# A change to a kernel

A Trainium2 kernel in raw Bass. Each change is traced through the code before it is run; then its result is given, and at the end why.

## The inputs

From the reference program:

~~~python
kernel_name = 'mk_xattn_ffn_d2_seqx_r4_1d46a8'
~~~

The reference program's inputs, by name, type and shape:

~~~text
x: float32 [2, 1024, 256]
ctx_1024: float32 [2, 77, 256]
fside_1x1xSxS2_0: float32 [1, 1, 1024, 77]
mask_BxSxS2_if1: int32 [2, 1024, 77]
L0_xattn_Wq: float32 [256, 256]
L0_xattn_Wk: float32 [256, 256]
L0_xattn_Wv: float32 [256, 256]
L0_xattn_Wo: float32 [256, 256]
L0_ffn_router_w: float32 [32, 256]
L0_ffn_router_bias: float32 [32]
L0_ffn_gate_w: float32 [32, 128, 256]
L0_ffn_up_w: float32 [32, 128, 256]
L0_ffn_down_w: float32 [32, 256, 128]
L0_ffn_sgate_w: float32 [512, 256]
L0_ffn_sup_w: float32 [512, 256]
L0_ffn_sdown_w: float32 [256, 512]
L1_xattn_Wq: float32 [256, 256]
L1_xattn_bq: float32 [256]
L1_xattn_Wk: float32 [256, 256]
L1_xattn_bk: float32 [256]
L1_xattn_Wv: float32 [256, 256]
L1_xattn_bv: float32 [256]
L1_xattn_Wo: float32 [256, 256]
L1_xattn_bo: float32 [256]
L1_ffn_gate_w: float32 [8, 256]
L1_ffn_gate_b: float32 [8]
L1_ffn_expert_bias: float32 [8]
L1_ffn_w1: float32 [8, 256, 1024]
L1_ffn_b1: float32 [8, 1024]
L1_ffn_w2: float32 [8, 1024, 256]
L1_ffn_b2: float32 [8, 256]
~~~

## The kernel

This version passes the check below. Parts that the changes do not touch are left out, as marked.

~~~python
from contextlib import ExitStack
import concourse.bass as bass
import numpy as np
from concourse import mybir
F32 = mybir.dt.float32
BF16 = mybir.dt.bfloat16
I32 = mybir.dt.int32
U32 = mybir.dt.uint32
ALU = mybir.AluOpType
ACT = mybir.ActivationFunctionType
AX = mybir.AxisListType
P = 128
B, S, D = 2, 1024, 256
S2 = 77
N = B * S
NT = N // P
# ... lines 17 to 20 left out
KC = D // P
H, DH = 16, 16
HG = 4
NG = H // HG
PC = (H * S2 + P - 1) // P
LASTROWS = H * S2 - (PC - 1) * P
VC = DH + 1
E0, TOPK, F0 = 32, 4, 128
FS = 512
# ... lines 30 to 34 left out
TILES0 = (N * TOPK - E0) // P + E0
# ... lines 36 to 45 left out
ND = 12
# ... lines 47 to 52 left out
def landed(i, n, per=1):
    return 16 * per * (i // n + 1)
def turns(tiles, v, n=4):
    return (tiles - v + n - 1) // n
def build(nc, A):
    ctx = ExitStack()
    with ctx:
# ... lines 60 to 81 left out
        U = sb("U", [P, UW])
# ... lines 83 to 88 left out
        sgu_w, o = cut(R2, o, (KC, 2 * FS))
        sdown_w, o = cut(R2, o, (FS // P, D))
# ... lines 91 to 151 left out
        hs = [None, None]
        o = temp_at
        hs[0], o = cut(U, o, (FS,))
        hs[1], o = cut(U, o, (FS,))
        th, o = cut(U, o, (FS,))
        hsT, o = cut(U, o, (FS // P, P))
# ... lines 158 to 176 left out
        ident = sb("ident", [P, P])
# ... lines 178 to 195 left out
        xT = sb("xT", [P, KC, P])
        xrT = sb("xrT", [P, KC, P])
# ... lines 198 to 230 left out
        hsd = [None, None]
        hsd[0], o = cut(R2, o, (FS,))
        hsd[1], o = cut(R2, o, (FS,))
        thd, o = cut(R2, o, (FS,))
        hsTd, o = cut(R2, o, (FS // P, P))
        rows_d = []
# ... lines 237 to 245 left out
        o = temp_at + 4 * FS
# ... lines 247 to 253 left out
        idx_all = sb("idx_all", [P, PLAN0], I32)
# ... lines 255 to 260 left out
        plan_e = sb("plan_e", [1, PLAN0], I32)
        y0 += [xr[0][:, :], xr[1][:, :]]
# ... lines 263 to 269 stand in the diff
        phases = [0]
        def phase_barrier(eng, k):
# ... lines 272 to 301 left out
        R0, R1S = RTL
        SH = Sems("sh", rows=4, gu_mm=2)
        EX = [Sems("ex0", gath=NXG, out=4), Sems("ex1", gath=4, gath3=2, out=4)]
        block = ctx.enter_context(nc.Block())
        place = [0]
        def steps(eng, step, first, lo, hi, last, unroll):
            assert lo % unroll == 0 and (hi - lo) % unroll == 0
            for t in range(first, lo):
                place[0] = t % unroll
                step(t)
            with eng.Fori(0, (hi - lo) // unroll) as k:
                for u in range(unroll):
                    place[0] = u
                    step(unroll * k + (lo + u))
# ... lines 316 to 319 left out
            return (place[0] + j) % n
        def attention_steps(step, last=NT + 2):
# ... lines 322 to 328 stand in the diff
            ahead = TOPK * (t + 6) if t < -1 else TOPK * 4 + (TOPK + 1) * (t + 2)
            return min(NT * TOPK, ahead, TOPK * (t + NYG + 4))
        def has(t, lo, hi):
            return lo <= t < hi
        def experts0_steps(eng, step):
            steps(eng, step, -6, 4, PLAN0 - 8, TILES0 - 1, 4)
        def experts1_steps(eng, step):
            steps(eng, step, -5, E1, PLAN1 - 8, TILES1 - 1, 4)
        def load_expert(eng, regs, i, v, ne):
            if isinstance(i, int) and i < E1 and ne == E1:
# ... lines 339 to 341 left out
        def expert1(eng, regs, i, v):
            return i if isinstance(i, int) and i < E1 else expert(eng, regs, v, E1)
        def expert(eng, regs, v, ne):
            return eng.snap(regs[v], min_val=0, max_val=ne - 1)
        def wait_apart(eng, sem, n):
            eng.wait_ge(sem, n)
            if not isinstance(n, int):
                eng.sem_inc(waited_apart, 1)
        def on(t, j, tiles=NT):
            return not isinstance(t, int) or 0 <= t + j < tiles
# ... lines 352 to 368 left out
        def _(sp):
# ... lines 370 to 383 left out
            sp.dma_start(sgu_w, A["sgu"]).then_inc(shared_in, 16)
            sp.dma_start(sdown_w, A["sdown"]).then_inc(shared_in, 16)
# ... lines 386 to 464 left out
        def _(pool):
# ... lines 466 to 520 left out
            pool.wait_ge(R0["idx_all"], 2)
# ... lines 522 to 524 left out
            def rows(i):
# ... lines 526 to 545 left out
        def _(act):
# ... lines 547 to 549 left out
            def kv(l):
                K = KV
                for b in range(B):
                    act.wait_ge(K["v_mm"], B * l + b + 1)
                    if l == 0:
                        act.activation(v_sb[0:S2, b, :], bank[2 + b][0:S2, 0:D], ACT.Copy).then_inc(K["v_sb"], 1)
            kv(0)
            def attention(l):
                T, TL = AT, ATL[l]
                def transposed(n, g):
                    act.wait_ge(T["pt_mm"], 3 * n + g + 1)
                    act.activation(pT[:, 4 * g:4 * g + 4, :].rearrange("p c n -> p (c n)"), bank[5 + g][:, :],
                                   ACT.Copy).then_inc(T["pt"], 1)
                def exps(t, n, g):
                    u = par(1)
                    act.wait_ge(T["mx"], 2 * n + 3 + g)
                    for h in range(8 * g, 8 * g + 8):
                        ins = act.activation(sc[u][:, h * S2:(h + 1) * S2], sc[u][:, h * S2:(h + 1) * S2],
                                             ACT.Exp, bias=mx[u][:, h:h + 1])
                    return ins
                def rows_to_route(n):
                    act.wait_ge(RT["xt_mm"], n)
                    act.activation(xrT[:, :, :].rearrange("p c n -> p (c n)"), bank[4][:, 0:D],
                                   ACT.Copy).then_inc(RT["xt"], 1)
                def step(t):
# ... lines 575 to 577 left out
                        transposed(n, 0)
                    if on(t, 2):
# ... lines 580 to 590 stand in the diff
                    if on(t, 0):
                        act.wait_ge(T["pt_mm"], 3 * n + 3)
# ... lines 593 to 598 stand in the diff
                            ins = act.activation(qT[:, :, :].rearrange("p c n -> p (c n)"), bank[4][:, 0:D],
                                                 ACT.Copy, scale=DH ** -0.5)
# ... lines 601 to 604 left out
                        ins.then_inc(T["q"], 1)
                    if l == 0 and on(t, 1):
# ... lines 607 to 612 stand in the diff
                        rows_to_route(n)
                    if on(t, 0):
                        act.wait_ge(T["ot_mm"], n + 1)
                        act.activation(oT[:, :, :].rearrange("p c n -> p (c n)"), bank[7][:, 0:D],
                                       ACT.Copy).then_inc(T["ot"], 1)
                    if l == 1 and on(t, -1):
                        rows_to_route(n)
                def step_and_shared(t):
# ... lines 621 to 629 stand in the diff
                T, n = AT, 2 * NT - 1
                act.wait_ge(T["pt_mm"], 3 * n + 2)
                act.activation(pT[:, 4:8, :].rearrange("p c n -> p (c n)"), bank[6][:, :], ACT.Copy).then_inc(T["pt"], 1)
                act.wait_ge(T["pt_mm"], 3 * n + 3)
                act.activation(pT[:, 8, :], bank[1][:, 0:P], ACT.Copy)
                act.activation(pT[0:LASTROWS, 9, :], bank[1][0:LASTROWS, P:2 * P], ACT.Copy).then_inc(T["pt"], 1)
                act.wait_ge(T["ot_mm"], n + 1)
                act.activation(oT[:, :, :].rearrange("p c n -> p (c n)"), bank[7][:, 0:D], ACT.Copy).then_inc(T["ot"], 1)
                for m in (n, n + 1):
                    act.wait_ge(RT["xt_mm"], m)
# ... lines 640 to 664 stand in the diff
                                   ACT.Copy).then_inc(X0["xt"], 1)
                if on(s, 1, TILES0):
                    act.wait_ge(X0["ht_mm"], s + 2)
                    act.activation(hT0[(u + 1) % 2], bank[4 + (u + 1) % 2][:, 0:P], ACT.Copy).then_inc(X0["ht"], 1)
                if on(s, 2, TILES0):
                    act.wait_ge(X0["h_mm"], s + 3)
                    need(act, X0["h"], s + 1)
                    act.activation(th0[u], bank[2 + u][:, 0:F0], ACT.Silu).then_inc(X0["th"], 1)
# ... lines 673 to 678 left out
            act.activation(list1, bank[0][:, 0:P], ACT.Copy).then_inc(R1S["listed"], 1)
            X1 = EX[1]
            def experts1(s):
                u = par(0)
                v = 1 - u
                if on(s, 2, TILES1):
                    act.wait_ge(X1["xt_mm"], s + 3)
                    need(act, X1["h_mm"], 2 * s + 2)
                    act.activation(xgT1[u].rearrange("p c n -> p (c n)"), bank[0][:, 0:D],
                                   ACT.Copy).then_inc(X1["xt"], 1)
# ... lines 689 to 701 left out
        def _(pe):
            def keep_busy(n, b=7):
                for _ in range(n):
                    pe.matmul(bank[b][:, :], ones16[:, :], ones16[:, 0:1].to_broadcast([P, 512]), start=True, stop=True)
# ... lines 706 to 708 left out
            def kv_v_mm(l):
                K, W = KV, attn_w[l]
                if l == 0:
                    pe.wait_ge(kv_w_in, 32)
                else:
                    pe.wait_ge(attn_in[1], 16 * 6)
                for b in range(B):
                    for c in range(KC):
                        mm = pe.matmul(kv_v[l][b], ctxT[:, c, b * S2:(b + 1) * S2], W["Wv"][:, c, :],
                                       start=(c == 0), stop=(c == KC - 1))
                    mm.then_inc(K["v_mm"], 1)
            def kv_k_mm(l):
                K, W = KV, attn_w[l]
                if l == 1:
                    pe.wait_ge(K["v_sb"], 2 * B)
                for m in range(KC):
                    for c in range(KC):
                        mm = pe.matmul(kv_k[l][m], W["Wk"][:, c, m * P:(m + 1) * P], ctxT[:, c, :],
                                       start=(c == 0), stop=(c == KC - 1))
                    mm.then_inc(K["k_mm"], 1)
# ... lines 729 to 731 left out
            def attention(l):
# ... lines 733 to 770 left out
                def weigh(t, n):
# ... lines 772 to 774 left out
                    for c in range(PC):
                        if c in (0, 4, 8):
                            pe.wait_ge(T["pt"], 3 * n + c // 4 + 1)
                        rows = P if c < PC - 1 else LASTROWS
# ... lines 779 to 795 left out
                def route_turned(v):
                    for c in range(KC):
                        mm = pe.transpose(bank[4][:, c * P:(c + 1) * P], xr[v][:, c * P:(c + 1) * P], ident[:, :])
                    mm.then_inc(RT["xt_mm"], 1)
# ... lines 800 to 804 left out
                def step0(t):
# ... lines 806 to 831 left out
                    if on(t, -1):
                        if t == NT:
                            shared(-1, 0, ND)
                        if t == NT - 1:
                            pe.wait_ge(T["copied"], 2 * NT)
                            keep_busy(4, 0)
# ... lines 838 to 840 left out
                        elif on(t, -2):
                            pe.wait_ge(RT["lg"], n - 1)
                        route_turned(par(-1))
                    if t == -1:
                        keep_busy(6)
                    if t == NT - 1:
                        shared(-2, 0, ND)
                    if on(t, 0):
                        output_turned(n)
                def step1(t):
# ... lines 851 to 855 left out
                    if on(t, 2):
                        if on(t, -2):
# ... lines 858 to 864 stand in the diff
                        pe.wait_ge(T["ot"], n)
                    if on(t, -3):
# ... lines 867 to 874 left out
                        project(n)
                    if on(t, 0):
# ... lines 877 to 888 stand in the diff
                    if on(t, 0):
                        output_turned(n)
                    if on(t, -1):
                        pe.wait_ge(RT["xn"], n)
                        if on(t, 2):
                            pe.wait_ge(T["q"], n + 3)
# ... lines 895 to 903 stand in the diff
            def last_tile1():
                T, TL, W, n = AT, ATL[1], attn_w[1], 2 * NT - 1
                u = (NT - 1) % 2
                def turned(c, dst):
                    rows = min(P, H * S2 - c * P)
                    return pe.transpose(dst[0:rows, :], sc[u][:, c * P:c * P + rows], ident[:, :])
                def pv(c):
                    rows = P if c < PC - 1 else LASTROWS
                    cols = 3 * VC if c < PC - 1 else 2 * VC
                    return pe.matmul(bank[7][:, HEAD0[c] * VC:HEAD0[c] * VC + cols], pT[0:rows, c, :],
                                     vbd[1][0:rows, batch(NT - 1, 0) * PC + c, 0:cols],
# ... lines 915 to 921 left out
                def logits(k, b):
                    pe.wait_ge(RT["xt"], NT + k + 1)
                    for c in range(KC):
                        mm = pe.matmul(bank[b][:, 0:E1], xrT[:, c, :], rw[1][:, c, :], start=(c == 0), stop=(c == KC - 1))
# ... lines 926 to 931 left out
                def rows_turned(k):
# ... lines 933 to 935 left out
                    mm.then_inc(RT["xt_mm"], 1)
# ... lines 937 to 950 left out
                pe.wait_ge(T["copied"], 2 * n + 3)
# ... lines 952 to 992 left out
            def ranks():
                dst = bank[7][:, :].rearrange("p (t e) -> p t e", t=NT)
                pe.wait_ge(RT["planned"], 1)
                pe.matmul(dst, tri[:, :], chosen[:, :, :], start=True, stop=True, skip_group_check=True)
                for t in range(NT - 1):
                    mm = pe.matmul(dst[:, t + 1:, :], ones16[:, :],
                                   chosen[:, t:t + 1, :].to_broadcast([P, NT - 1 - t, E0]),
                                   start=False, stop=True, skip_group_check=True)
                mm.then_inc(R0["rk_mm"], 1)
            def counts0():
                pe.wait_ge(R0["chosen"], NT)
                pe.wait_ge(AT["x"], NT)
                for t in range(NT):
                    mm = pe.matmul(bank[7][:, 0:E0], ones16[:, :], chosen[:, t, :], start=(t == 0),
                                   stop=(t == NT - 1))
                mm.then_inc(RT["c_mm"], 1)
            def plan_experts0():
                pe.wait_ge(RT["planned"], 7)
                pe.wait_ge(R0["chain"], 2)
                pe.transpose(bank[7][0:1, 0:PLAN0], tile_e[0:PLAN0, :], ident[0:PLAN0, 0:PLAN0]).then_inc(
                    RT["turned"], 1)
# ... lines 1014 to 1034 left out
                pe.wait_ge(R1S["pick"], 1)
                pe.matmul(bank[7][:, P:P + PLAN1], list1, pick1, start=True, stop=True).then_inc(R1S["picked"], 1)
# ... lines 1037 to 1072 stand in the diff
                if t == 3:
                    rows_of_tiles(0)
# ... lines 1075 to 1077 left out
                if has(t + 2, lo, hi):
                    pe.wait_ge(SH["rows"][(t + 2) % 4], landed(t + 2, 4))
# ... lines 1080 to 1096 stand in the diff
            X0 = EX[0]
            pe.wait_ge(experts0_in, 16 * NT)
            pe.wait_ge(R0["plan_e"], 1)
            pe_experts = [pe.alloc_register(f"pe_expert{i}") for i in range(8)]
            def experts0(s):
                u = s % 2
                v = 1 - u
                if on(s, 3, TILES0):
                    pe.wait_ge(X0["gath"][(s + 3) % NXG], landed(s + 3, NXG))
                    need(pe, X0["xt"], s + 2)
                    for c in range(KC):
                        mm = pe.transpose(bank[v][:, c * P:(c + 1) * P], xg0[(s + 3) % NXG][:, c * P:(c + 1) * P],
                                          ident[:, :])
                    mm.then_inc(X0["xt_mm"], 1)
                if on(s, 2, TILES0):
                    e = expert(pe, pe_experts, (s + 2) % 8, E0)
                    pe.wait_ge(X0["xt"], s + 3)
                    need(pe, X0["h"], s + 1)
# ... lines 1115 to 1118 left out
                    mm.then_inc(X0["h_mm"], 1)
                if on(s, 1, TILES0):
                    pe.wait_ge(X0["h"], s + 2)
                    need(pe, X0["ht"], s)
                    pe.transpose(bank[4 + v][:, 0:P], h0[v], ident[:, :]).then_inc(X0["ht_mm"], 1)
                if on(s, 0, TILES0):
                    e = expert(pe, pe_experts, s % 8, E0)
                    pe.wait_ge(X0["ht"], s + 1)
                    need(pe, X0["y"], s - 1)
                    pe.matmul(bank[6 + u][:, 0:D], hT0[u], down_w[:, bass.ds(e, 1), :].rearrange("p a n -> p (a n)"),
                              start=True, stop=True).then_inc(X0["dn_mm"], 1)
# ... lines 1130 to 1133 left out
            shared(ND - 1, 0, ND)
            for s in range(-2, TILES0):
# ... lines 1136 to 1143 stand in the diff
            X1 = EX[1]
            pe.wait_ge(w2_in, 16 * 4 * E1)
            def experts1(s):
                u = par(0)
                v = 1 - u
                if on(s, 2, TILES1):
                    pe.wait_ge(X1["gath"][par(2, 4)], landed(s + 2, 4))
                    need(pe, X1["xt"], s + 2)
                    for c in range(KC):
                        mm = pe.transpose(bank[0][:, c * P:(c + 1) * P], xg1[par(2, 4)][:, c * P:(c + 1) * P],
                                          ident[:, :])
                    mm.then_inc(X1["xt_mm"], 1)
                if on(s, 1, TILES1):
                    pe.wait_ge(X1["xt"], s + 2)
                    pe.wait_ge(w1_in[par(1)], landed(s + 1, 2) + 48)
                    need(pe, X1["h"], s)
                    need(pe, X1["ht"], s)
# ... lines 1161 to 1167 left out
                if on(s, 0, TILES1):
# ... lines 1169 to 1172 left out
                    for c in range(FC1):
                        if c == 0:
                            pe.wait_ge(X1["h"], s + 1)
                        if c == FC1 // 2:
                            pe.wait_ge(X1["ht"], s + 1)
# ... lines 1178 to 1180 left out
                    mm.then_inc(X1["dn_mm"], 1)
# ... lines 1182 to 1184 left out
        def _(dve):
# ... lines 1186 to 1193 left out
            def var_eps(R, n, u):
                dve.wait_ge(R["stats"], 2 * n + 2)
                dve.tensor_scalar(ve[:, u:u + 1], mv[:, u, 1:2], EPS, None, ALU.add).then_inc(R["ve"], 1)
            def layer_norm(R, dst, t, n, u):
                dve.wait_ge(R["rstd"], n + 1)
                dve.tensor_scalar(dst[:, :], x[:, bass.ds(t, 1), :].rearrange("p a n -> p (a n)"),
                                  mv[:, u, 0:1], rstd[:, u:u + 1], ALU.subtract, ALU.mult).then_inc(R["xn"], 1)
# ... lines 1201 to 1234 left out
            def chosen0(k):
# ... lines 1236 to 1243 left out
                dve.tensor_tensor(chosen[:, k, :], two[:, 0], two[:, 1], ALU.add).then_inc(R0["chosen"], 1)
            def attention(l):
# ... lines 1246 to 1248 left out
                if l == 1:
                    dve.wait_ge(bias_in[1], 16)
                    dve.wait_ge(route_in[1], 32)
                    dve.tensor_tensor(rb[1][:, 0, :], rb[1][:, 0, :], rb[1][:, 1, :], ALU.add).then_inc(
# ... lines 1253 to 1255 left out
                def combine(t, j):
                    u = t % NYG
                    xt_ = x[:, bass.ds(t, 1), :].rearrange("p a n -> p (a n)")
                    if j == 0:
                        dve.wait_ge(TL["gath"][u], landed(t, NYG, TOPK))
                    else:
                        dve.wait_ge(TL["summing"], 3 * t + j)
                    dve.scalar_tensor_tensor(
                        out=xt_, in0=yg[:, u * TOPK + j, :], scalar=wgt[:, bass.ds(t * TOPK + j, 1)],
                        in1=xt_, op0=ALU.mult, op1=ALU.add).then_inc(
                            TL["x_comb"] if j == TOPK - 1 else TL["summing"], 1)
                def maxima(n, u, g):
                    s3 = sc[u].rearrange("p (h k) -> p h k", h=H)
                    dve.wait_ge(T["copied"], 2 * n + g + 1)
                    dve.tensor_reduce(mx[u][:, 8 * g:8 * g + 8], s3[:, 8 * g:8 * g + 8, :], AX.X,
                                      ALU.max, negate=(l == 1)).then_inc(T["mx"], 1)
                def attended(t, n):
# ... lines 1273 to 1276 left out
                    dve.tensor_tensor(xt_, bank[7][:, 0:D], xt_, ALU.add).then_inc(T["x"], 1)
                def step(t):
# ... lines 1279 to 1281 left out
                    if l == 0 and isinstance(t, int) and t == -2:
# ... lines 1283 to 1286 left out
                    if l == 0 and isinstance(t, int) and t == -1:
                        values(0, 0, PC)
                    if l == 0 and isinstance(t, int) and t == 1:
                        values(0, PC, B * PC)
                    if l == 0 and isinstance(t, int) and t == FIRST - 4:
                        dve.wait_ge(x_rest_in, 16)
                    if l == 1 and on(t, -3):
                        dve.wait_ge(TL["rk_mm"], t - 2)
                        dve.wait_ge(T["wo_mm"], n)
                        dve.tensor_tensor(ohr1, bank[7][:, RK1:RK1 + E1], oh1[par(-3)], ALU.mult).then_inc(TL["ohr"], 1)
                    if on(t, -2):
                        dve.wait_ge(RT["lg_mm"], m)
                        if l == 1:
                            dve.wait_ge(T["wo_mm"], n)
                        got = bank[7][:, LG1:LG1 + E1] if l else bank[4][:, 0:E0]
# ... lines 1302 to 1308 stand in the diff
                        dve.max(m8[w][:, :], lg[:, 0:ne]).then_inc(RT["mx"], 1)
                    if l == 1 and on(t, -3):
                        dve.wait_ge(TL["ohr"], t - 2)
# ... lines 1312 to 1317 stand in the diff
                        wait_apart(dve, RT["mx"], m)
                        dve.max_index(i8[w][:, :], m8[w][:, :], lg[:, 0:ne]).then_inc(RT["ix"], 1)
                    if l == 1 and on(t, 3):
                        combine(t + 3, 3)
# ... lines 1322 to 1335 left out
                    if l == 1 and on(t, -3):
                        dve.wait_ge(TL["rank"], t - 2)
                        dve.scalar_tensor_tensor(out=slot[:, bass.ds(t - 3, 1)], in0=ef[:, bass.ds(t - 3, 1)],
                                                 scalar=float(N), in1=rk[:, 0:1], op0=ALU.mult,
                                                 op1=ALU.add).then_inc(TL["slot"], 1)
# ... lines 1341 to 1357 left out
                    if on(t, 0):
# ... lines 1359 to 1362 left out
                        dve.tensor_tensor(o_sb[:, :].rearrange("p (h d) -> p h d", h=H), o3[:, :, 0:DH],
                                          rs[:, :].unsqueeze(2).to_broadcast([P, H, DH]),
                                          ALU.mult).then_inc(T["on"], 1)
                    if on(t, -1):
                        u = par(-1)
                        need(dve, RT["xt_mm"], n - 2)
                        need(dve, RT["saved"][u], 16 * ((n - 1) // 2))
                        layer_norm(RT, xr[u], t - 1, n - 1, 2 + u)
                    if l == 1 and on(t, -2):
                        dve.wait_ge(TL["chosen"], t - 1)
                        dve.tensor_tensor(before1[:, bass.ds((t - 1) * E1, E1)], before1[:, bass.ds((t - 2) * E1, E1)],
                                          oh1[w], ALU.add).then_inc(TL["before"], 1)
                    if on(t, 3):
# ... lines 1376 to 1381 stand in the diff
                            bt = bias[0][:, bass.ds(tile_in_batch(t, 2), 1), :]
                        else:
                            bt = bias[1][:, bass.ds(t + 2, 1), :]
                        s3 = sc[u].rearrange("p (h k) -> p h k", h=H)
                        for g in range(2):
                            dve.wait_ge(T["sc_mm"], 2 * n + 5 + g)
                            for a in range(2):
                                q = 2 * g + a
                                ins = dve.tensor_tensor(s3[:, HG * q:HG * q + HG, :],
                                                        bank[q][:, 0:HG * S2].rearrange("p (h k) -> p h k", h=HG),
# ... lines 1392 to 1412 stand in the diff
                def read_logits(k, b):
                    dve.wait_ge(RT["lg_mm"], NT + k + 1)
                    dve.tensor_tensor(lg[:, 0:E1], bank[b][:, 0:E1], rb[1][:, 0, :], ALU.add).then_inc(RT["lg"], 1)
                def read_rank(k, b):
                    dve.wait_ge(TL["rk_mm"], k + 1)
                    dve.tensor_tensor(ohr1, bank[b][:, RK:RK + E1], oh1[k % 2], ALU.mult).then_inc(TL["ohr"], 1)
# ... lines 1419 to 1421 left out
                def rank(k):
                    dve.wait_ge(TL["ohr"], k + 1)
                    dve.tensor_reduce(rk[:, 0:1], ohr1, AX.X, ALU.add).then_inc(TL["rank"], 1)
# ... lines 1425 to 1427 left out
                def slot_of(k):
                    dve.wait_ge(TL["rank"], k + 1)
                    dve.scalar_tensor_tensor(out=slot[:, k:k + 1], in0=ef[:, k:k + 1], scalar=float(N), in1=rk[:, 0:1],
                                             op0=ALU.mult, op1=ALU.add).then_inc(TL["slot"], 1)
# ... lines 1432 to 1438 left out
                def counted(k):
                    dve.wait_ge(TL["chosen"], k + 1)
                    dve.tensor_tensor(before1[:, (k + 1) * E1:(k + 2) * E1], before1[:, k * E1:(k + 1) * E1],
                                      oh1[k % 2], ALU.add).then_inc(TL["before"], 1)
                def attended(k):
                    dve.wait_ge(T["wo_mm"], NT + k + 1)
                    dve.wait_ge(TL["x_bias"], k + 1)
                    dve.tensor_tensor(x[:, k, :], bank[2][:, 0:D], x[:, k, :], ALU.add).then_inc(T["x"], 1)
                def normed(k):
                    dve.wait_ge(RT["xt_mm"], NT + k - 1)
# ... lines 1449 to 1453 left out
                dve.tensor_copy(pT[:, 0:4, :].rearrange("p c n -> p (c n)"), bank[5][:, :]).then_inc(T["copied"], 1)
# ... lines 1455 to 1465 left out
                dve.tensor_tensor(o_sb[:, :].rearrange("p (h d) -> p h d", h=H), o3[:, :, 0:DH],
                                  rs[:, :].unsqueeze(2).to_broadcast([P, H, DH]), ALU.mult).then_inc(T["on"], 1)
# ... lines 1468 to 1597 left out
            def rows0():
# ... lines 1599 to 1601 left out
                dve.tensor_tensor(idx_all[:, :], bank[7][:, 0:PLAN0], idx_tens[:, :], ALU.add).then_inc(
                    R0["idx_all"], 1)
            def split1(lo, hi, m):
# ... lines 1605 to 1608 left out
                dve.tensor_scalar(lo_i[:, lo:hi], slot[:, lo:hi], P - 1, None, ALU.bitwise_and).then_inc(split, 1)
                dve.wait_ge(split, m + 4)
                dve.tensor_copy(hi_f[:, lo:hi], hi_i[:, lo:hi]).then_inc(split, 1)
                dve.tensor_copy(lo_f[:, lo:hi], lo_i[:, lo:hi]).then_inc(split, 1)
# ... lines 1613 to 1620 left out
            def rows1():
                listed = bank[7][:, P:P + PLAN1]
                dve.wait_ge(R1S["picked"], 1)
                dve.tensor_scalar(idx_tens[:, 0:PLAN1], listed, 0.0, float(SKIP), ALU.is_equal,
                                  ALU.mult).then_inc(R1S["plan"], 1)
                plan = R1S["plan"]
                dve.wait_ge(plan, 4)
                dve.scalar_tensor_tensor(out=idx_all[:, 0:PLAN1], in0=listed, scalar=-1.0, in1=idx_tens[:, 0:PLAN1],
                                         op0=ALU.add, op1=ALU.add).then_inc(R0["idx_all"], 1)
# ... lines 1630 to 1634 left out
                dve.tensor_reduce(past1[0:1, :], passed1[0:1], AX.X, ALU.add).then_inc(plan, 1)
# ... lines 1636 to 1638 left out
            def weights():
                w3 = wgt[:, :].rearrange("p (t j) -> p t j", t=NT)
                dve.wait_ge(RTL[0]["exp"], 1)
                dve.tensor_reduce(es, w3, AX.X, ALU.add).then_inc(RTL[0]["weighing"], 1)
# ... lines 1643 to 1645 left out
                dve.tensor_tensor(w3, w3, er.unsqueeze(2).to_broadcast([P, NT, TOPK]), ALU.mult)
            def shared(t, lo, hi):
                if has(t, lo, hi):
                    dve.wait_ge(SH["dn_mm"], t + 1)
                    xt_ = x[:, bass.ds(t, 1), :].rearrange("p a n -> p (a n)")
# ... lines 1651 to 1661 stand in the diff
                    if t == 0:
                        plan0()
                    if t == 1:
                        places0()
                    if t == 2:
                        slots0()
                    if 3 <= t < 8:
                        tiles_of(3 * t - 8)
                    if t == 8:
                        rows0()
                shared(t, lo, hi)
                if lo == 0:
                    if t == 2:
                        tiles_of(0)
                    if 3 <= t < 8:
                        tiles_of(3 * t - 7)
                        tiles_of(3 * t - 6)
                    if t == ND - 2:
                        values_of_ctx1()
                    if t == ND - 1:
                        keys(1)
# ... lines 1683 to 1685 left out
            X0 = EX[0]
            def experts0(s):
                u = par(0)
                if isinstance(s, int) and s == 0:
                    dve.wait_ge(bias_in[1], 16)
                    dve.tensor_scalar(bias[1], bias[1].bitcast(I32), 0.0, MASKED, ALU.is_equal,
                                      ALU.mult).then_inc(KV["mask"], 1)
                if isinstance(s, int) and 0 <= s < 4:
                    values(1, s * B * PC // 4, (s + 1) * B * PC // 4)
                if on(s, 2, TILES0):
                    dve.wait_ge(X0["th"], s + 3)
                    dve.tensor_tensor(h0[u], th0[u], bank[2 + u][:, F0:2 * F0], ALU.mult).then_inc(X0["h"], 1)
                if on(s, 0, TILES0):
                    dve.wait_ge(X0["dn_mm"], s + 1)
                    need(dve, X0["out"][par(0, 4)], 16 * (s // 4))
                    dve.tensor_copy(y0[par(0, 4)], bank[6 + u][:, 0:D]).then_inc(X0["y"], 1)
# ... lines 1702 to 1790 left out
~~~

## The check

Each version is built for the chip and then run in the instruction-level simulator with its race detector on. The run must end, and the outputs must be finite and agree with the reference within bounds. A version can fail by a data race, a semaphore race, a deadlock, NaN or inf, wrong values, a read of memory that it has not written, or a refusal by the build. The simulator fills memory that was never written with NaN and refuses most reads of bytes that still belong to an earlier tile.

## Change 1, to the kernel above

~~~diff
--- before.py
+++ after.py
@@ -263,7 +263,8 @@
         xg1 += [xn[0][:, :], xn[1][:, :]]
         rows_in = [xn[0][:, :], xn[1][:, :], xr[0][:, :], xr[1][:, :]]
         bank = [ctx.enter_context(nc.psum_tensor(f"bank{i}", [P, 512], F32)) for i in range(8)]
-        rows_T = [(bank[6], bank[5])[t] if t < 2 else bank[4] if t < ND else bank[7] for t in range(NT)]
+        rows_T = [(bank[6], bank[5])[t] if t < 2 else bank[4] if t < ND else bank[1] if t == ND else bank[7]
+                  for t in range(NT)]
         kv_v = [[bank[2 + b][0:S2, 0:D] for b in range(B)], [bank[7][0:S2, b * D:(b + 1) * D] for b in range(B)]]
         kv_k = [[bank[m][:, 0:B * S2] for m in range(KC)], [bank[7][:, m * B * S2:(m + 1) * B * S2] for m in range(KC)]]
         phase_end = sem("phase_end")
@@ -322,7 +323,6 @@
             for t in range(-5, last + 1):
                 place[0] = t % 2
                 step(t)
-        LATE = {-5: (ND - 2, ND - 1, ND), -3: (ND + 1,), -2: (ND + 2,)}
         def rows_asked(t):
             if t < -5:
                 return 0
@@ -580,11 +580,9 @@
                         act.wait_ge(T["xt_mm"], n + 3)
                         act.activation(xT[:, :, :].rearrange("p c n -> p (c n)"), bank[4][:, 0:D],
                                        ACT.Copy).then_inc(T["xt"], 1)
-                    if l == 1 and t == -2:
-                        shared(NT - 1, ND, NT)
                     if on(t, 0):
                         transposed(n, 1)
-                    if l == 1 and on(t, 1):
+                    if l == 1 and on(t, 1) and t >= 0:
                         ins = exps(t, n, 0)
                         if t == NT - 2:
                             ins.then_inc(T["p"], 1)
@@ -593,6 +591,8 @@
                         act.activation(pT[:, 8, :], bank[5][:, 0:P], ACT.Copy)
                         act.activation(pT[0:LASTROWS, 9, :], bank[5][0:LASTROWS, P:2 * P],
                                        ACT.Copy).then_inc(T["pt"], 1)
+                    if l == 1 and t == -2:
+                        late_turned(ND + 2)
                     if on(t, 2):
                         act.wait_ge(T["q_mm"], n + 3)
                         if l == 0:
@@ -607,6 +607,10 @@
                         u = par(1)
                         act.wait_ge(T["sub"], n + 2)
                         act.activation(sc[u], sc[u], ACT.Exp).then_inc(T["p"], 1)
+                    if l == 1 and t == -1:
+                        late_gated(NT - 1)
+                        exps(t, n, 0)
+                        late_turned(NT - 1)
                     if l == 1 and on(t, 1):
                         exps(t, n, 1).then_inc(T["p"], 1)
                     if l == 0 and on(t, -1):
@@ -621,9 +625,14 @@
                     if l == 0 and t == NT:
                         shared(-2, 0, ND)
                         shared(-1, 0, ND)
-                    if l == 1 and t in LATE:
-                        for a in LATE[t]:
-                            shared(a, ND, NT)
+                    if l == 1 and t == -5:
+                        late_gated(ND)
+                        late_rows(ND + 1)
+                    if l == 1 and t in (-4, -3):
+                        a = ND + t + 4
+                        late_gated(a + 1)
+                        late_turned(a)
+                        late_rows(a + 2)
                     step(t)
                 attention_steps(step_and_shared, (NT + 2, NT - 2)[l])
             def last_tile1():
@@ -640,25 +649,38 @@
                     act.activation(xrT[:, :, :].rearrange("p c n -> p (c n)"), bank[4][:, 0:D],
                                    ACT.Copy).then_inc(RT["xt"], 1)
             def shared(t, lo, hi):
-                th_, hsT_, xT_ = (th, hsT, xT) if lo == 0 else (thd, hsTd, xrT)
                 if has(t + 1, lo, hi):
                     act.wait_ge(SH["gu_mm"][0], t + 2)
                     need(act, SH["h"], t + 1)
-                    act.activation(th_, bank[2 * ((t + 1) % 2)][:, :], ACT.Silu).then_inc(SH["th"], 1)
+                    act.activation(th, bank[2 * ((t + 1) % 2)][:, :], ACT.Silu).then_inc(SH["th"], 1)
                 if has(t, lo, hi):
                     act.wait_ge(SH["ht_mm"], t + 1)
                     need(act, SH["dn_mm"], t)
-                    act.activation(hsT_.rearrange("p c n -> p (c n)"), bank[5][:, :], ACT.Copy).then_inc(SH["ht"], 1)
+                    act.activation(hsT.rearrange("p c n -> p (c n)"), bank[5][:, :], ACT.Copy).then_inc(SH["ht"], 1)
                 if has(t + 2, lo, hi):
                     act.wait_ge(SH["xt_mm"], t + 3)
-                    act.activation(xT_[:, :, :].rearrange("p c n -> p (c n)"), rows_T[t + 2][:, 0:D],
+                    act.activation(xT[:, :, :].rearrange("p c n -> p (c n)"), rows_T[t + 2][:, 0:D],
                                    ACT.Copy).then_inc(SH["xt"], 1)
+            def late_rows(a):
+                act.wait_ge(SH["xt_mm"], a + 1)
+                act.activation(xrT[:, :, :].rearrange("p c n -> p (c n)"), rows_T[a][:, 0:D],
+                               ACT.Copy).then_inc(SH["xt"], 1)
+            def late_gated(a):
+                act.wait_ge(SH["gu_mm"][0], a + 1)
+                act.wait_ge(SH["h"], a)
+                act.activation(thd, bank[2 * (a % 2)][:, :], ACT.Silu).then_inc(SH["th"], 1)
+            def late_turned(a):
+                act.wait_ge(SH["ht_mm"], a + 1)
+                act.wait_ge(SH["dn_mm"], a)
+                act.activation(hsTd.rearrange("p c n -> p (c n)"), bank[5][:, :], ACT.Copy).then_inc(SH["ht"], 1)
             attention(0)
             for t in range(ND):
                 shared(t, 0, ND)
             X0 = EX[0]
             def experts0(s):
                 u = par(0)
+                if isinstance(s, int) and s == TILES0 - 2:
+                    late_rows(ND)
                 if on(s, 3, TILES0):
                     act.wait_ge(X0["xt_mm"], s + 4)
                     act.activation(xgT0[(u + 1) % 2].rearrange("p c n -> p (c n)"), bank[(u + 1) % 2][:, 0:D],
@@ -858,7 +880,7 @@
                             pe.wait_ge(RT["xt"], n - 1)
                         rows_turned(n, par(2))
                     if t == -2:
-                        shared(NT - 1, ND, NT)
+                        late_turned(ND + 2)
                     if on(t, 0):
                         transpose_p(n, u, 1)
                     if on(t, -1):
@@ -877,12 +899,21 @@
                         last_blocks(n, u)
                     if on(t, 2):
                         queries(n)
+                    if t == -2:
+                        late_down(ND + 2)
+                        pe.wait_ge(SH["h"], NT - 1)
+                    if t == -1:
+                        pe.wait_ge(T["copied"], 2 * NT + 2)
+                        late_gate(NT - 1)
+                        late_up(NT - 1)
+                        pe.wait_ge(SH["h"], NT)
                     if on(t, 0):
                         weigh(t, n)
                     if on(t, 2):
                         scores(t, n)
                     if t == -1:
-                        keep_busy(14)
+                        late_turned(NT - 1)
+                        late_down(NT - 1)
                     if t == NT - 2:
                         pe.wait_ge(T["copied"], 2 * NT * 2)
                         keep_busy(4, 0)
@@ -895,9 +926,17 @@
                         route_turned(par(-1))
                 step = (step0, step1)[l]
                 def step_and_shared(t):
-                    if l == 1 and t in LATE:
-                        for a in LATE[t]:
-                            shared(a, ND, NT)
+                    if l == 1 and t == -5:
+                        late_gate(ND)
+                        late_up(ND)
+                        late_rows(ND + 1)
+                    if l == 1 and t in (-4, -3):
+                        a = ND + t + 4
+                        late_gate(a + 1)
+                        late_turned(a)
+                        late_up(a + 1)
+                        late_rows(a + 2)
+                        late_down(a)
                     step(t)
                 pe.wait_ge(route_in[l], 32)
                 attention_steps(step_and_shared, (NT + 2, NT - 2)[l])
@@ -1037,36 +1076,33 @@
             def shared(t, lo, hi):
                 u = t % 2
                 v = 1 - u
-                late = lo == ND
-                xT_, hs_, hsT_ = (xrT, hsd, hsTd) if late else (xT, hs, hsT)
                 if t == -2:
                     pe.wait_ge(shared_in, 32)
                 def hidden(a):
                     for c in range(KC):
-                        mm = pe.matmul(bank[2 * v + a][:, :], xT_[:, c, :], sgu_w[:, c, a * FS:(a + 1) * FS],
+                        mm = pe.matmul(bank[2 * v + a][:, :], xT[:, c, :], sgu_w[:, c, a * FS:(a + 1) * FS],
                                        start=(c == 0), stop=(c == KC - 1))
                     mm.then_inc(SH["gu_mm"][a], 1)
                 if has(t + 1, lo, hi):
                     pe.wait_ge(SH["xt"], t + 2)
                     need(pe, SH["h"], t)
                     hidden(0)
-                if not late:
-                    if t == 0:
-                        counts0()
-                    if t == 1:
-                        ranks()
-                    if t == 2:
-                        plan_experts0()
-                    if t == ND - 2:
-                        pe.wait_ge(R0["idx_all"], 1)
-                        kv_v_mm(1)
-                    if t == ND - 1:
-                        kv_k_mm(1)
+                if t == 0:
+                    counts0()
+                if t == 1:
+                    ranks()
+                if t == 2:
+                    plan_experts0()
+                if t == ND - 2:
+                    pe.wait_ge(R0["idx_all"], 1)
+                    kv_v_mm(1)
+                if t == ND - 1:
+                    kv_k_mm(1)
                 if has(t, lo, hi):
                     pe.wait_ge(SH["h"], t + 1)
                     need(pe, SH["ht"], t)
                     for c in range(FS // P):
-                        mm = pe.transpose(bank[5][:, c * P:(c + 1) * P], hs_[u][:, c * P:(c + 1) * P], ident[:, :])
+                        mm = pe.transpose(bank[5][:, c * P:(c + 1) * P], hs[u][:, c * P:(c + 1) * P], ident[:, :])
                     mm.then_inc(SH["ht_mm"], 1)
                 if has(t + 1, lo, hi):
                     hidden(1)
@@ -1080,17 +1116,47 @@
                     need(pe, SH["xt"], t + 2)
                     if t == 0:
                         pe.wait_ge(RT["lg"], NT)
-                    src = rows_d[t + 2 - ND] if late else rows_in[(t + 2) % 4]
                     for c in range(KC):
-                        mm = pe.transpose(rows_T[t + 2][:, c * P:(c + 1) * P], src[:, c * P:(c + 1) * P], ident[:, :])
+                        mm = pe.transpose(rows_T[t + 2][:, c * P:(c + 1) * P],
+                                          rows_in[(t + 2) % 4][:, c * P:(c + 1) * P], ident[:, :])
                     mm.then_inc(SH["xt_mm"], 1)
                 if has(t, lo, hi):
                     pe.wait_ge(SH["ht"], t + 1)
                     need(pe, SH["x"], t)
                     for c in range(FS // P):
-                        mm = pe.matmul(bank[6][:, 0:D], hsT_[:, c, :], sdown_w[:, c, :], start=(c == 0),
+                        mm = pe.matmul(bank[6][:, 0:D], hsT[:, c, :], sdown_w[:, c, :], start=(c == 0),
                                        stop=(c == FS // P - 1))
                     mm.then_inc(SH["dn_mm"], 1)
+            def late_rows(a):
+                pe.wait_ge(SH["rows"][a % 4], landed(a, 4))
+                pe.wait_ge(SH["xt"], a)
+                for c in range(KC):
+                    mm = pe.transpose(rows_T[a][:, c * P:(c + 1) * P], rows_d[a - ND][:, c * P:(c + 1) * P], ident[:, :])
+                mm.then_inc(SH["xt_mm"], 1)
+            def late_half(a, g):
+                for c in range(KC):
+                    mm = pe.matmul(bank[2 * (a % 2) + g][:, :], xrT[:, c, :], sgu_w[:, c, g * FS:(g + 1) * FS],
+                                   start=(c == 0), stop=(c == KC - 1))
+                mm.then_inc(SH["gu_mm"][g], 1)
+            def late_gate(a):
+                pe.wait_ge(SH["xt"], a + 1)
+                pe.wait_ge(SH["h"], a - 1)
+                late_half(a, 0)
+            def late_up(a):
+                late_half(a, 1)
+            def late_turned(a):
+                pe.wait_ge(SH["h"], a + 1)
+                pe.wait_ge(SH["ht"], a)
+                for c in range(FS // P):
+                    mm = pe.transpose(bank[5][:, c * P:(c + 1) * P], hsd[a % 2][:, c * P:(c + 1) * P], ident[:, :])
+                mm.then_inc(SH["ht_mm"], 1)
+            def late_down(a):
+                pe.wait_ge(SH["ht"], a + 1)
+                pe.wait_ge(SH["x"], a)
+                for c in range(FS // P):
+                    mm = pe.matmul(bank[6][:, 0:D], hsTd[:, c, :], sdown_w[:, c, :], start=(c == 0),
+                                   stop=(c == FS // P - 1))
+                mm.then_inc(SH["dn_mm"], 1)
             attention(0)
             for t in range(ND - 1):
                 shared(t, 0, ND)
@@ -1136,8 +1202,10 @@
                 if s == 0:
                     pe.wait_ge(SH["x"], ND)
                     pe.wait_ge(KV["k_sb"], 2 * KC)
+                if s == TILES0 - 2:
+                    late_rows(ND)
                 experts0(s)
-            pe.wait_ge(X0["y"], TILES0)
+            pe.wait_ge(X0["y"], TILES0 - 1)
             attention(1)
             last_tile1()
             keep_busy(16, 6)
@@ -1302,7 +1370,7 @@
                         dve.tensor_tensor(lg[:, 0:ne], got, rb[l][:, 0, :], ALU.add).then_inc(RT["lg"], 1)
                     if l == 1 and on(t, -1):
                         attended(t, n)
-                    if on(t, 1):
+                    if on(t, 1) and not (l == 1 and t == -1):
                         maxima(n + 1, par(1), 1)
                     if on(t, -2):
                         wait_apart(dve, RT["lg"], m)
@@ -1312,6 +1380,11 @@
                         dve.tensor_reduce(rk[:, 0:1], ohr1, AX.X, ALU.add).then_inc(TL["rank"], 1)
                     if l == 0 and on(t, -1):
                         attended(t, n)
+                    if l == 1 and t == -1:
+                        late_sum(ND + 2)
+                    if l == 1 and t in (-1, 0):
+                        for j in range(2):
+                            combine(t + 3, j)
                     if l == 1 and on(t, 3):
                         combine(t + 3, 2)
                     if on(t, -2):
@@ -1376,6 +1449,8 @@
                         u = par(3)
                         need(dve, T["xt_mm"], n + 2)
                         layer_norm(T, xn[u], t + 3, n + 3, u)
+                    if l == 1 and t == -1:
+                        late_hidden(NT - 1)
                     if on(t, 2):
                         u = par(2)
                         if l == 0:
@@ -1392,21 +1467,28 @@
                                                         bt.to_broadcast([P, HG, S2]), ALU.add)
                                 if a == 1:
                                     ins.then_inc(T["copied"], 1)
-                                elif l == 1 and on(t, 4):
+                                elif l == 1 and on(t, 4) and t >= 0:
                                     combine(t + 4, g)
                         maxima(n + 2, u, 0)
+                        if l == 1 and t == -2:
+                            maxima(n + 2, u, 1)
                     elif l == 1 and on(t, 4):
                         for j in range(2):
                             combine(t + 4, j)
                 def step_and_shared(t):
                     if l == 0 and t == NT + 1:
                         shared_step(-1, 0, ND)
-                    if l == 1 and t in LATE:
-                        for a in LATE[t]:
-                            shared_step(a, ND, NT)
-                    if l == 1 and t == -1:
-                        shared_step(NT - 1, ND, NT)
+                    if l == 1 and t == -5:
+                        late_hidden(ND)
+                    if l == 1 and t == -4:
+                        late_hidden(ND + 1)
+                        late_sum(ND)
                     step(t)
+                    if l == 1 and t == -3:
+                        late_hidden(ND + 2)
+                        late_sum(ND + 1)
+                    if l == 1 and t == 0:
+                        late_sum(NT - 1)
                 attention_steps(step_and_shared, (NT + 2, NT - 2)[l])
             def last_tile1():
                 T, TL, n = AT, ATL[1], 2 * NT - 1
@@ -1651,11 +1733,17 @@
                     dve.tensor_tensor(xt_, bank[6][:, 0:D], xt_, ALU.add).then_inc(SH["x"], 1)
             def shared_hidden(t, lo, hi):
                 u = (t + 1) % 2
-                hs_, th_ = (hsd, thd) if lo == ND else (hs, th)
                 if has(t + 1, lo, hi):
                     dve.wait_ge(SH["th"], t + 2)
                     dve.wait_ge(SH["gu_mm"][1], t + 2)
-                    dve.tensor_tensor(hs_[u], th_, bank[2 * u + 1][:, :], ALU.mult).then_inc(SH["h"], 1)
+                    dve.tensor_tensor(hs[u], th, bank[2 * u + 1][:, :], ALU.mult).then_inc(SH["h"], 1)
+            def late_hidden(a):
+                dve.wait_ge(SH["th"], a + 1)
+                dve.wait_ge(SH["gu_mm"][1], a + 1)
+                dve.tensor_tensor(hsd[a % 2], thd, bank[2 * (a % 2) + 1][:, :], ALU.mult).then_inc(SH["h"], 1)
+            def late_sum(a):
+                dve.wait_ge(SH["dn_mm"], a + 1)
+                dve.tensor_tensor(x[:, a, :], bank[6][:, 0:D], x[:, a, :], ALU.add).then_inc(SH["x"], 1)
             def shared_step(t, lo, hi):
                 shared_hidden(t, lo, hi)
                 if lo == 0:
~~~

### Trace

1. Hunks in order.
 - Setup: `rows_T[12]` becomes `bank[1]`, tiles 13..15 keep `bank[7]`; `LATE` is removed.
 - ACT: `exps(t,n,0)` only for t >= 0; `late_turned(14)` at t=-2; `late_gated(15)`, `exps`, `late_turned(15)` at t=-1; late calls at t=-5..-3; `late_rows(ND)` at expert step `TILES0 - 2`. Touches thd, hsTd, xrT and `SH` th/ht/xt.
 - PE: late gate, up, turned, rows and down pieces, banks 0-3, 5, 6, 7 and 1; waits on `T["copied"]` and `SH["h"]`; the `X0["y"]` wait falls by one.
 - DVE: `late_hidden` and `late_sum` placed step by step, `maxima` half 1 of tile 0 moved to t=-2, `combine` halves moved.

2. Constants: N = 2048, NT = 16, ND = 12, so late tiles are 12..15. TILES0 = (8192-32)//128 + 32 = 95. In layer 1, n = 16 + t, and on PE, ACT and DVE t runs -5..14 as a plain Python loop.

3. Does early `late_rows(ND)` hit a live bank 1? It runs at s=93. The last `X0` row transposes are tile 94 at s=91 (bank 0) and tile 93 at s=90 (bank 1). At s=92 PE waits `X0["xt"]` for s+3 = 95, so ACT has read both. Expert banks 2..7 are distinct from bank 1. ACT waits `SH["xt_mm"]` 13, which PE raises before its own s=93 work, so no cycle appears. The SP load of `rows_d` and its timing are left out.

4. Is `pe.wait_ge(X0["y"], TILES0 - 1)` enough? Tile 93 used bank 7, tile 94 bank 6. The first attention write to bank 7 is `late_rows(13)`: y >= 94 covers it. Bank 6 is first written by `late_down(12)`, needing `SH["ht"]` 13, which needs `SH["h"]` 13, from `late_hidden(12)`, queued on DVE behind the tile-94 copy. The Trainium skill's Vector page says the next op does not start until the pipe empties, and VectorE is strict FIFO; that orders the copy's read.

5. Tiles 12 and 13. At t=-5 PE gates 12 into bank 0 with xt >= 13, ups into bank 1 (ACT has read it, same wait), then rows 13 go to bank 7. ACT overwrites xrT only after `xt_mm` 14; those transposes follow `late_up(12)` on PE, and the TensorE page says MATMULs complete in program order. At t=-4 gate 13 takes bank 2 and up 13 bank 3; ACT rewrites thd after `SH["h"]` 13; `late_down(12)` waits ht 13 and x 12; DVE `late_sum(12)` follows dn_mm 13. At t=-3 `late_down(13)` waits x 13, raised at t=-4.

6. Tile 14. PE at t=-2 waits h 15 before `late_turned(14)`. `late_down(14)` waits ht 15 and x 14; DVE raises x 14 after step(-3). The wait h 15 precedes `scores`, so banks 0 and 1 have been read. ACT does `late_turned(14)` before waiting on `q_mm`, and PE issues `queries` before `late_down(14)`: no cycle.

7. The moved DVE work. `maxima(16,.,1)` at t=-2 waits copied 34 and gives mx 34; t=-1 adds `maxima(17,.,0)`. Tile 2's `combine` j=0,1 move to t=-1 and still precede j=2; `summing` reaches 7, 8, then 9 as `3*t + j` requires. Tile 3 moves likewise to t=0. The counts hold.

8. Tile 15. At t=-1 PE waits copied 34, gates into bank 2, ups into bank 3, waits h 16, scores, then `late_turned(15)` into bank 5 and `late_down(15)` into bank 6. DVE's reader is `late_sum(NT - 1)`, placed after `step(t)` with t == 0. Who next writes bank 6? ACT's `transposed(n, 1)` reads `bank[5 + g]`, bank 6, and at t=0 PE runs `transpose_p(n, u, 1)` to fill it. The body of `transpose_p` is left out, but ACT's read fixes its destination.

9. Does anything hold that write until the sum? PE would need, directly or through a chain of waits, something raised after the sum, such as `SH["x"]` 16. No printed late wait asks for it: `late_down(15)` asks x >= 15, and no later `late_down` exists. Before, `shared_step(NT - 1, ...)` stood before DVE's step(-1), so `maxima(...,1)` in that step, then `exps`, then `T["p"]` carried the order. Now mx 34 is raised at t=-2, ACT exponentiates tile 0 at t=-1, and that chain no longer passes through `late_sum(15)`.

10. DVE's step(0) must finish before the sum, and its `on(t, 0)` block normalises tile 16's weighed values for `T["on"]`. `weigh` waits `T["pt"]` at 3n+2 for c=4, raised by ACT after reading bank 6. So the t=0 transposes replace the down product before `late_sum(15)` reads it: x[:,15] receives transposed probabilities. That particular write is ordered before the read through PE, ACT, PE, DVE.

11. Next turn: at t=1 PE runs `transpose_p(17, u, 1)` on bank 6 again. `T["p"]` 18 needs mx 36, raised by `maxima(n+1, par(1), 1)` in the early part of DVE step(0); `T["pt"]` comes from ACT; the row norm for `rows_turned` is also before the sum. The printed waits on `T["copied"]` and on the logits do not follow the sum either. So PE's write and DVE's end-of-step-0 read of bank 6 are unordered, a TensorE write against a VectorE read of one bank and quadrant. The PSUM page says to semaphore-guard by bank × quadrant; no semaphore does so here.

12. Remaining places: bank 5 for t=0 is covered by ht 16 in `late_down(15)`; banks 2 and 3 by h 16; thd and hsTd rewrites by h and dn_mm waits.

13. Weighing: bank 6 holding tile 15's down product is reused with `SH["x"]` 16 not waited for by PE. Values would be wrong even on a lucky schedule, but a race detector would meet the unordered bank 6 accesses around t=1 before outputs are compared. The forecast is a data race, with wrong values second.

Verdict before the run: it fails with a data race (chance of passing: 5 in 100).

### Result

The version failed with a data race.

~~~text
PsumBankConflict: PSUM bank conflict (core 0): DVE READ(bank6) and the earlier PE WRITE(bank6) both use PSUM bank 6, partitions 0-31, and nothing orders them: the earlier instruction is PE instruction #1634 and engine DVE is only synchronized with PE instructions through #1622.
Prior Instruction I-8006 :  PE Matmult out=[dt.float32@bank6_set+384:[[512, 128], [1, 128]]] in=[dt.float32@ident_set:[[128, 128], [1, 128]], dt.float32@U_set+7660:[[11600, 128], [1, 128]]] start_tensor_calc=True stop_tensor_calc=True is_transpose=True tile_size=(128, 128) tile_position=(0, 0)  update:S[at_pt_mm]++1
Current Instruction I-11812 : DVE TensorTensor wait:S[sh_dn_mm]>=16 out=[dt.float32@X_set+3840:[[4096, 128], [1, 256]]] in=[dt.float32@bank6_set:[[512, 128], [1, 256]], dt.float32@X_set+3840:[[4096, 128], [1, 256]]] op=AluOpType.add  update:S[sh_x]++1
~~~

## Trying a fix

Step 11 found this. DVE's `sh_dn_mm` >= 16 read into `X_set+3840` is `late_sum(NT - 1)`; PE #1634, beyond DVE's #1622, is a bank 6 probability transpose. The sum must precede `step(0)`, and PE must await `SH["x"]` 16: that wait alone would deadlock.

~~~diff
--- before.py
+++ after.py
@@ -882,4 +882,6 @@
                     if t == -2:
                         late_turned(ND + 2)
+                    if t == 0:
+                        pe.wait_ge(SH["x"], NT)
                     if on(t, 0):
                         transpose_p(n, u, 1)
@@ -1484,10 +1486,10 @@
                         late_hidden(ND + 1)
                         late_sum(ND)
+                    if l == 1 and t == 0:
+                        late_sum(NT - 1)
                     step(t)
                     if l == 1 and t == -3:
                         late_hidden(ND + 2)
                         late_sum(ND + 1)
-                    if l == 1 and t == 0:
-                        late_sum(NT - 1)
                 attention_steps(step_and_shared, (NT + 2, NT - 2)[l])
             def last_tile1():
~~~

PE raises `SH["dn_mm"]` 16 at t=-1 without needing anything from DVE's step 0, so the moved sum can finish, and its `SH["x"]` 16 releases the bank 6 transposes at t=0. All later ones follow on PE. No count changes. The new risk is a circular wait through a left-out line; otherwise a second fault may lie beyond t=0, where the first run stopped. Passing is likely. Chance of passing: 84 in 100.

The patched version passed the check.

The run confirms that the early sum and PE's wait on `SH["x"]` 16 together pass; neither hunk was run alone, and the patched version was not run on a chip. It cures the fault and the overwrite at t=0. "must precede `step(0)`" is too strong: a place inside it, ahead of `on(t, 0)`, would do. The forecast that PE raises `SH["dn_mm"]` 16 without DVE's step 0 rested on the left-out body of `scores`, which PE runs before `late_down(NT - 1)`. DVE's step 0 now starts behind the product, so the change's place for this sum is given up; its other moves stay.

## Why change 1 failed

The rule is from the PSUM page: guard a bank × quadrant with a semaphore, whatever columns are used. Before the change, `shared_step(NT - 1, ND, NT)` ran ahead of DVE's `step(-1)`, so `maxima`, `exps` and `T["p"]` ordered the bank's next use after the sum. The change put `late_sum(NT - 1)` behind DVE's `step(0)` and raised that maximum at t=-2, and PE waited on nothing raised after the sum before it wrote the bank again.

A chip would be harmed too: the lost product follows from the code, and the PSUM page says colliding reads mostly return wrong data, even at disjoint columns.

The trace in hindsight. Steps 8 to 11 decided it: bank 6 reused with `SH["x"]` 16 not awaited by PE. The result confirms the inferred destination of `transpose_p`, and its sync point fits step 11's t=1 group.

Step 4 is overstated: "the next op does not start until the pipe empties". The Trainium skill's Vector page adds that a next op that is not held starts earlier. The order of the copy's read rests on strict FIFO and on `SH["h"]` 13 being raised later.

Steps 8 and 11 leaned on left-out PE lines: the transposes' body and their waits. Step 3 left the SP load open.

The second fault, the t=0 overwrite in step 10, is absent from the patched version; its wrong value was not seen, since the checker stopped first.

To carry over. When a PSUM reader is moved later in a software-pipelined step, find the next access by another engine to the same bank and quadrant, here a TensorE write. Check that it waits, directly or through a chain of waits, for something raised after the read. Check also that the reader stands ahead of anything on its own engine that waits for that access.
